# Two-layer guided windowed-attention transformer block with adaptive layer norm

A Trainium2 kernel in raw Bass, and a series of changes to it. Each change is traced through the code, then its result is given.

The kernel works in turns of four slots over two streams; in the slots the engines take steps of projection, attention, feed-forward, new-unit and store work from `ORDER`. The tensor engine fills three rotating `dense` PSUM banks, and `filled` and `emptied` semaphores with counts from `BankTurns` order each fill and each read. A projection made in one slot leaves its values in `v` and, shifted by half a tile, in `v_cross`; the attention of the following slot reads both in "mix". The sync queue loads inputs and stores results, while scalar, vector and gpsimd engines normalise, rotate, exponentiate and split operands. Many dependencies within the vector engine are ordered by `Chain`, which counts an instruction on a semaphore and waits for it.

## The inputs

The reference program's inputs, by name, type and shape:

~~~text
L0_attn_embeddings: float32 [16, 256, 128]
L0_attn_guidance_trajectories: float32 [64, 128]
L0_ffn_wqkv: float32 [2, 128, 1536]
L0_ffn_q_scale: float32 [2, 64]
L0_ffn_k_scale: float32 [2, 64]
L0_ffn_wo: float32 [2, 512, 128]
L0_ffn_ln_g: float32 [2, 128]
L0_ffn_ln_b: float32 [2, 128]
L0_ffn_w1: float32 [2, 128, 682]
L0_ffn_b1: float32 [2, 682]
L0_ffn_w2: float32 [2, 341, 128]
L0_ffn_b2: float32 [2, 128]
L0_c: float32 [16, 128]
L0_wmod: float32 [128, 768]
~~~

## The kernel

This version passes the check below. Parts that the changes do not touch are left out, as marked.

~~~python
from contextlib import ExitStack
import concourse.bass as bass
from concourse import mybir
F32 = mybir.dt.float32
F32R = mybir.dt.float32r
BF16 = mybir.dt.bfloat16
I32 = mybir.dt.int32
ALU = mybir.AluOpType
ACT = mybir.ActivationFunctionType
AX_X = mybir.AxisListType.X
P = 128
SEQ = 256
TILES = 4
UNIT = TILES * P
HEADS, DH, WIN = 8, 64, 64
INNER = HEADS * DH
HID = int(P * 4 * 2 / 3)
HID_CHUNKS = [(0, 128), (128, 128), (256, HID - 256)]
GUIDES = 64
DEPTH = 2
QKV = 3 * INNER
GUIDANCE = 0.4
VW = DH + 1
WEIGHED = P + 1 + GUIDES
VS = P + 2
RSQRT_SEED = float(0x5F3759DF - (1 << 22))
NEWTON = 11
ROW_LN_G, ROW_LN_B, ROW_B2, ROW_B1 = 0, DEPTH, 2 * DEPTH, 3 * DEPTH
N_ROWS = ROW_B1 + 6 * DEPTH
MOD_SA, MOD_CA, MOD_GA, MOD_SB, MOD_CB, MOD_GB = range(6)
FF, NEW, PROJ, STORE = "ff", "new", "proj", "store"
def steps(text):
    return [tuple(int(word) if word.isdigit() else word for word in name.split(".")) for name in text.split()]
ORDER = {
# ... lines 35 to 76 left out
BANKS_OF = {(FF, "stats"): 1, (FF, "norm"): 1, (FF, "up"): 2, (FF, "down"): 1, (STORE, "turn"): 1,
            (NEW, "turn"): 1, (NEW, "dots"): 2, (NEW, "mix"): 1, (NEW, "sum"): 2, (NEW, "stream"): 1,
            (PROJ, "tile"): 1}
DENSE_BANKS = 3
COS_ON_POOL = (0,)
def unit_of(i, slot, kind):
    if kind == NEW:
        return i if slot == 2 else i + 1
    if kind == PROJ:
        return i - 1 if slot < 2 else i
    if kind == "a":
        return i if slot == 3 else i - 1
    return i - 1
def runs(i, slot, step, turns):
    return not isinstance(i, int) or 0 <= unit_of(i, slot, step[0]) < turns
class BankTurns:
    def __init__(self, turns):
        self.turns = turns
        self.bank = {}
        place = 0
        self.steps = []
        for slot in range(4):
            for step in ORDER["pe"][slot]:
                for n in range(BANKS_OF.get(step[:2], 0) if step[0] != "a" else 0):
                    self.bank[(slot, step, n)] = place % DENSE_BANKS
                    self.steps.append((slot, step, n))
                    place += 1
    def before(self, i, key):
        count = 0
        for other in self.steps:
            if other == key:
                break
            if self.bank[other] == self.bank[key] and runs(i, other[0], other[1], self.turns):
                count += 1
        return count
    def whole(self, i, bank):
        return sum(self.bank[k] == bank and runs(i, k[0], k[1], self.turns) for k in self.steps)
    def of(self, i, slot, step, n=0):
        key = (slot, step, n)
        bank = self.bank[key]
        full = self.whole(None, bank)
        if isinstance(i, int):
            return bank, sum(self.whole(j, bank) for j in range(-1, i)) + self.before(i, key)
        return bank, i * full + (self.whole(-1, bank) + self.whole(0, bank) - full + self.before(None, key))
def past(count):
    return not isinstance(count, int) or count > 0
def adaln_block(nc, x, traj, wqkv, q_scale, k_scale, wo, ln_g, ln_b, w1, b1, w2, b2, c, wmod,
# ... lines 124 to 128 left out
    with ExitStack() as ctx:
        def sb(name, shape, dt=F32):
            return ctx.enter_context(nc.sbuf_tensor(name, shape, dt))
        def sem(name):
            return ctx.enter_context(nc.semaphore(name))
        dense = [ctx.enter_context(nc.psum_tensor(f"dense{k}", [P, 512], F32)) for k in range(DENSE_BANKS)]
        pair = [[ctx.enter_context(nc.psum_tensor(f"pair{k}{m}", [P, 512], F32)) for m in range(2)] for k in range(2)]
        mixed = ctx.enter_context(nc.psum_tensor("mixed", [P, 512], F32))
# ... lines 137 to 209 left out
            sem("setup_pe"), sem("setup_act"), sem("setup_dve"), sem("setup_pool"))
        weights_ready = sem("weights_ready")
        filled = [sem(f"filled{k}") for k in range(DENSE_BANKS)]
        emptied = [sem(f"emptied{k}") for k in range(DENSE_BANKS)]
        x_loaded, x_used, stored = [sem("x_loaded0"), sem("x_loaded1")], [sem("x_used0"), sem("x_used1")], sem("stored")
        ff_shifted, ff_self, ff_seeded, ff_rooted = sem("ff_shifted"), sem("ff_self"), sem("ff_seeded"), sem("ff_rooted")
        ff_newton, new_newton, qk_newton = sem("ff_newton"), sem("new_newton"), sem("qk_newton")
        ff_hi, ff_lo = sem("ff_hi"), sem("ff_lo")
        new_self, new_seeded, new_rooted, new_normed = sem("new_self"), sem("new_seeded"), sem("new_rooted"), sem("new_normed")
        new_steps, new_squares, new_exp = sem("new_steps"), sem("new_squares"), sem("new_exp")
        new_sims, new_weighed = sem("new_sims"), sem("new_weighed")
        qkv_shifted, qkv_hi, qkv_lo = sem("qkv_shifted"), sem("qkv_hi"), sem("qkv_lo")
        squared, summed, cosine_part, added = sem("squared"), sem("summed"), sem("cosine_part"), sem("added")
        qk_self, qk_seeded, qk_rooted, qk_ready = sem("qk_self"), sem("qk_seeded"), sem("qk_rooted"), sem("qk_ready")
        final_scaled = sem("final_scaled")
        turned, kept, scored, maxed = sem("turned"), sem("kept"), sem("scored"), sem("maxed")
        exped, flipped, flip_kept = sem("exped"), sem("flipped"), sem("flip_kept")
        mixed_full, mix_self, mix_normed = sem("mixed_full"), sem("mix_self"), sem("mix_normed")
        out_turned, out_kept, projected, attended = sem("out_turned"), sem("out_kept"), sem("projected"), sem("attended")
        def att(i, slot):
            return 1 - slot % 2, (0, 1, 1, 0)[slot], i * 4 + slot - 3
        def stream(slot):
            return slot % 2
        def ff(i, slot):
            return (0 if slot < 2 else 1), i * 4 + slot - 4, i * 4 + slot - 3
        def new(i, slot):
            return i * 2 + slot - 1
        def store(i, slot):
            return i * 2 + slot - 4
        def proj(i, slot):
            return (1 if slot < 2 else 0), i * 4 + slot - 2
        def bank(i, slot, step, n=0):
            return dense[bank_turns.of(i, slot, step, n)[0]]
        def filled_at(i, slot, step, n=0):
            b, before = bank_turns.of(i, slot, step, n)
            return filled[b], before + 1
        def read_at(i, slot, step, n=0):
            b, before = bank_turns.of(i, slot, step, n)
            return emptied[b], before + 1
        def read_before(i, slot, step, n=0):
            b, before = bank_turns.of(i, slot, step, n)
            return emptied[b], before
        def refilled(i, slot, step, n=0):
            return past(bank_turns.of(i, slot, step, n)[1])
        def empty(i, slot, step, n=0):
            return emptied[bank_turns.of(i, slot, step, n)[0]]
        def every_turn(eng, name, take, after_first=None):
            def turn(i):
                for slot in range(4):
                    for step in ORDER[name][slot]:
                        if runs(i, slot, step, turns):
                            take(i, slot, step)
# ... lines 262 to 269 left out
        def rot(layer, t, which):
            row = tables[:, layer, t % 2, which, :].rearrange("p (o a b) -> p o a b", o=1, a=2)
            return row.broadcast_to([P, HEADS, 2, DH // 2])
        ROW_LOADS = 3 + 4 * DEPTH
        def flat(tile):
            return tile[:, :, :].rearrange("p a b -> p (a b)")
        def of_seq(row, unit, s, b):
            at = unit * 4 + 2 * s + b
            return mod[:, row, at:at + 1] if isinstance(unit, int) else mod[:, row, bass.ds(at, 1)]
        block = ctx.enter_context(nc.Block())
        @block.sync
        def _(sp):
            def load_x(unit, s):
                at = unit * 4 + 2 * s
                seqs = x[bass.ds(at, 2)] if not isinstance(unit, int) else x[at:at + 2]
                sp.dma_start(x_in[s][:, :, :], seqs.rearrange("b (t p) d -> p (b t) d", p=P)).then_inc(x_loaded[s], 16)
            load_x(0, 0)
            sp.dma_start(eye_s[:, :], eye).then_inc(const_in, 16)
            sp.dma_start(crow, c).then_inc(const_in, 16)
            sp.dma_start(wmod_s, wmod).then_inc(const_in, 16)
            sp.dma_start(guides[:, :], traj).then_inc(const_in, 16)
            sp.dma_start(rotary_s, rotary).then_inc(table_in, 16)
            sp.dma_start(masks_s, masks).then_inc(table_in, 16)
            sp.dma_start(scales_s[:, :, 0, :], q_scale.partition_broadcast(P)).then_inc(table_in, 16)
            sp.dma_start(scales_s[:, :, 1, :], k_scale.partition_broadcast(P)).then_inc(table_in, 16)
            sp.wait_ge(rows_cleared, 1)
            for row, rows in ((ROW_LN_G, ln_g), (ROW_LN_B, ln_b), (ROW_B2, b2)):
                sp.dma_start(vectors[row:row + DEPTH, :], rows).then_inc(rows_in, 16)
            for l in range(DEPTH):
                for m in range(2):
                    row = ROW_B1 + 6 * l + 3 * m
                    sp.dma_start(vectors[row:row + 2, :],
                                 b1[l, m * HID:m * HID + 2 * P].rearrange("(c p) -> c p", p=P)).then_inc(rows_in, 16)
                    sp.dma_start(vectors[row + 2:row + 3, 0:HID - 2 * P],
                                 b1[l:l + 1, m * HID + 2 * P:(m + 1) * HID]).then_inc(rows_in, 16)
            sp.dma_start(stage_q, wqkv.rearrange("l d n -> d l n")).then_inc(w_in, 16)
            sp.dma_start(stage_1, w1.rearrange("l d n -> d l n")).then_inc(w_in, 16)
            sp.dma_start(band_s[:, :, :], band).then_inc(stored, 16)
            load_x(0, 1)
            for l in range(DEPTH):
                sp.dma_start(wo_s[:, l, :, :], wo[l].rearrange("(c p) d -> p c d", p=P)).then_inc(wo_in, 16)
                sp.dma_start(w2_s[:, l, 0:2, :], w2[l, 0:2 * P].rearrange("(c p) d -> p c d", p=P)).then_inc(wo_in, 16)
                sp.dma_start(w2_s[0:HID - 2 * P, l, 2, :], w2[l, 2 * P:HID]).then_inc(wo_in, 16)
            def store_result(i, slot):
                s = stream(slot)
                sp.wait_ge(*read_at(i, slot, (STORE, "turn")))
                at = (i - 1) * 4 + 2 * s
                seqs = out[bass.ds(at, 2)] if not isinstance(i, int) else out[at:at + 2]
                sp.dma_start(seqs.rearrange("b (t p) d -> p (b t) d", p=P), result).then_inc(stored, 16)
            def turn(i, last):
                for slot in (2, 3):
                    s = stream(slot)
                    if runs(i, slot, (STORE, "turn"), turns):
                        store_result(i, slot)
                    if not last:
                        sp.wait_ge(x_used[s], i + 1)
                        load_x(i + 1, s)
            turn(0, False)
            with sp.Fori(1, turns - 1) as i:
                turn(i, False)
            turn(turns - 1, True)
            turn(turns, True)
            sp.wait_ge(stored, 16 * (units + 1))
        @block.tensor
        def _(pe):
            def done(ins, i, slot, step, n=0):
                ins.then_inc(filled[bank_turns.of(i, slot, step, n)[0]], 1)
            def turn_four(to, rows):
                for k in range(4):
                    last = pe.transpose(to[:, k * P:(k + 1) * P], rows(k), eye_s[:, :])
                return last
            pe.wait_ge(const_in, 64)
# ... lines 342 to 359 left out
            def attention(i, slot, step):
# ... lines 361 to 400 left out
                elif what == "flip":
                    for m in range(2):
                        pe.wait_ge(exped, 2 * tau + m + 1)
                        turn_four(banks[m], lambda k: probs[:, 2 * (t % 2) + m, k, :]).then_inc(flipped, 1)
                elif what == "mix":
                    for m in range(2):
                        pe.wait_ge(flip_kept, 2 * tau + m + 1)
                        if m == 0 and past(2 * tau):
                            pe.wait_ge(mix_normed, 2 * tau - 1)
                        if t == 0 and m == 0:
                            if past(before):
                                pe.wait_ge(attended, before)
                        if m == 0:
                            if slot:
                                pe.wait_ge(*read_at(i, slot - 1, (PROJ, "tile", t, 2)))
                        for hh in range(4):
                            head = 2 * hh + m
                            for w in range(2):
                                values = v_cross[s][:, t // 2, head, :] if (t % 2 and w == 0) else v[s][:, t, head, :]
                                last = pe.matmul((mixed, banks[1])[m][w * WIN:(w + 1) * WIN, hh * VW:(hh + 1) * VW],
                                                 probs_t[:, 2 * (t % 2) + m, hh, w * WIN:(w + 1) * WIN], values,
                                                 start=True, stop=True)
                        last.then_inc(mixed_full, 1)
                elif what == "out":
                    pe.wait_ge(mix_normed, 2 * tau + 2)
                    turn_four(banks[0], lambda k: o_rows[:, t % 2, k * P:(k + 1) * P]).then_inc(out_turned, 1)
            def split_product(to, w_hi, w_lo, h_cols):
                pe.matmul(to, w_hi, h_hi[:, h_cols], start=True, stop=False)
                pe.matmul(to, w_hi, h_lo[:, h_cols], start=False, stop=False)
                return pe.matmul(to, w_lo, h_hi[:, h_cols], start=False, stop=True)
            def feed_forward(i, slot, step):
# ... lines 432 to 440 left out
                elif what == "norm":
                    pe.wait_ge(*read_at(i, slot, (FF, "stats")))
                    if refilled(i, slot, step):
                        pe.wait_ge(*read_before(i, slot, step))
# ... lines 445 to 457 left out
                elif what == "down":
# ... lines 459 to 461 left out
                    for k, (_, n) in enumerate(HID_CHUNKS):
                        pe.wait_ge(*read_at(i, slot, (FF, "up", k), 1))
                        last = pe.matmul(to[:, :], w2_s[0:n, layer, k, :], hidden[0:n, k, :], start=(k == 0), stop=(k == 2))
                    done(last, i, slot, step)
            def new_unit(i, slot, step):
# ... lines 467 to 497 left out
                elif what == "sum":
                    pe.wait_ge(*read_at(i, slot, (NEW, "mix")))
                    for m in range(2):
                        if refilled(i, slot, step, m):
# ... lines 502 to 539 left out
            def take(i, slot, step):
                if step[0] == "a":
                    attention(i, slot, step)
                elif step[0] == FF:
                    feed_forward(i, slot, step)
                elif step[0] == NEW:
                    new_unit(i, slot, step)
                elif step[0] == PROJ:
                    projections(i, slot, step)
                elif step == (STORE, "turn"):
                    pe.wait_ge(final_scaled, store(i, slot) + 1)
                    if refilled(i, slot, step):
                        pe.wait_ge(*read_before(i, slot, step))
                    to = bank(i, slot, step)
                    done(turn_four(to, lambda k: hn[:, k * P:(k + 1) * P]), i, slot, step)
            def after_first():
                for t in range(TILES):
                    pe.wait_ge(*read_at(0, 3, (PROJ, "tile", t, 2)))
            every_turn(pe, "pe", take, after_first)
        @block.scalar
        def _(act):
            act.wait_ge(const_in, 64)
            act.activation(crow, crow, ACT.Silu).then_inc(setup_act, 1)
            def attention(i, slot, step):
# ... lines 564 to 597 left out
                elif what == "out":
# ... lines 599 to 601 left out
                    act.activation(o_t[:, :, t * P:(t + 1) * P], banks[0][:, :].rearrange("p (k n) -> p k n", k=4),
                                   ACT.Copy).then_inc(out_kept, 1)
            def shift(src, done_sem):
                act.activation(shifted[0:P // 2, :, :], src[0:P // 2, :, :], ACT.Copy)
                act.activation(shifted[P // 2:P, :, 1:SEQ], src[P // 2:P, :, 0:SEQ - 1], ACT.Copy).then_inc(done_sem, 1)
            def feed_forward(i, slot, step):
                layer, before, att_upto = ff(i, slot)
                what = step[1]
                if what == "stats":
                    act.wait_ge(attended, att_upto)
                    act.wait_ge(qkv_lo, min(proj(i, slot)[1] + slot // 2, 4 * turns) if isinstance(i, int)
                                else proj(i, slot)[1] + slot // 2)
                    shift(y_t[stream(slot)], ff_shifted)
# ... lines 615 to 620 left out
                elif what == "up":
# ... lines 622 to 627 left out
                    if chunk == 2:
                        act.wait_ge(*read_at(i, slot, (FF, "up", 0), 1))
                    row = ROW_B1 + 6 * layer + 3 + chunk
                    act.activation(gelu[0:n, chunk % 2, :], src[0:n, :], ACT.Gelu, bias=columns[0:n, row:row + 1],
# ... lines 632 to 634 left out
            def new_unit(i, slot, step):
# ... lines 636 to 668 left out
                elif what == "mix":
                    act.wait_ge(*filled_at(i, slot, step))
                    src = bank(i, slot, step)
                    act.activation(guide_mix, src[0:GUIDES, :], ACT.Copy).then_inc(empty(i, slot, step), 1)
            def projections(i, slot, step):
                layer, before = proj(i, slot)
                s = stream(slot)
                if step[1] == "split":
                    if slot < 2:
                        act.wait_ge(*read_at(i, slot, (FF, "down")))
                    elif slot == 3:
                        act.wait_ge(*read_at(i, 2, (NEW, "stream")))
                    elif isinstance(i, int) and i == 0:
                        act.wait_ge(*read_at(-1, 3, (NEW, "stream")))
                    shift((y_t if slot < 2 else y_new)[s], qkv_shifted)
                elif step[1] == "tile":
                    t, m = step[2:]
                    tau = 4 * before + t
                    act.wait_ge(*filled_at(i, slot, step))
                    src = bank(i, slot, step)
                    if m < 2:
                        if past(2 * tau + m - 1):
                            act.wait_ge(summed, 2 * tau + m - 1)
                        last = act.activation(squares[:, m, :], src[:, :], ACT.Square)
                        if m in COS_ON_POOL:
                            if past(2 * tau + m - 3):
                                act.wait_ge(added, 2 * tau + m - 3)
                            last = act.activation(turned_c[:, t % 2, m, :], src[:, :], ACT.Copy)
                        last.then_inc(squared, 1)
                    else:
                        half_rows = slice(0, WIN) if t % 2 else slice(WIN, P)
                        heads = src[:, :].rearrange("p (h d) -> p h d", h=HEADS)
                        act.activation(v_cross[s][half_rows, t // 2, :, 0:DH], heads[half_rows], ACT.Copy)
                        act.activation(v[s][:, t, :, 0:DH], heads, ACT.Copy).then_inc(empty(i, slot, step), 1)
            def take(i, slot, step):
                if step[0] == "a":
                    attention(i, slot, step)
                elif step[0] == FF:
                    feed_forward(i, slot, step)
                elif step[0] == NEW:
                    new_unit(i, slot, step)
                elif step[0] == PROJ:
                    projections(i, slot, step)
                elif step == (STORE, "scale"):
                    act.wait_ge(*read_at(i, slot, (FF, "down")))
                    for b in range(2):
                        last = act.activation(hn[:, b * SEQ:(b + 1) * SEQ], y_t[stream(slot)][:, b, :], ACT.Copy,
                                              scale=of_seq(MOD_GB, i - 1, stream(slot), b))
                    last.then_inc(final_scaled, 1)
            every_turn(act, "act", take)
        @block.vector
        def _(dve):
            class Chain:
                def __init__(self, sem_, base):
                    self.sem, self.count = sem_, base
                def done(self, ins, fixed=False):
                    ins.then_inc(self.sem, 1)
                    self.count = self.count + 1
                    dve.wait_ge(self.sem, self.count)
                    if fixed:
                        dve.tensor_copy(spare[:, :], three_halves[:, 0:1])
            def rsqrt_seed(root_, half_, ins_sem):
                dve.tensor_scalar(root_.bitcast(I32), half_.bitcast(I32), -0.5, RSQRT_SEED, ALU.mult, ALU.add).then_inc(ins_sem, 1)
            dve.memset(vectors, 0.0).then_inc(rows_cleared, 1)
            own = Chain(setup_self, 0)
# ... lines 734 to 781 left out
            def unit_length(s, before, p):
                pair_ = 2 * before + p
                dve.wait_ge(qk_rooted, pair_ + 1)
                dve.wait_ge(added, 4 * pair_ + 4)
                rows = qk[s][:, 2 * p:2 * p + 2, :].rearrange("p t (h d) -> p (t h) d", d=DH)
                dve.tensor_tensor(rows, rows, root[:, :].rearrange("p (h o) -> p h o", o=1)
                                  .broadcast_to([P, 4 * HEADS, DH]), ALU.mult).then_inc(qk_ready, 1)
            def attention(i, slot, step):
                s, layer, before = att(i, slot)
# ... lines 791 to 807 left out
                elif what == "mix":
                    for m in range(2):
# ... lines 810 to 815 left out
                        dve.tensor_tensor(
                            o_rows[:, t % 2, :].rearrange("p (k m d) -> p k m d", k=4, m=2)[:, :, m, :], heads[:, :, 0:DH],
                            sum_p[:, m, :].rearrange("p (k o) -> p k o", o=1).broadcast_to([P, 4, DH]),
                            ALU.mult).then_inc(mix_normed, 1)
            def layer_stats(src, moments_, mean_var_, half_, root_, chain, seeded):
                for j in range(TILES):
                    last = dve.bn_stats(moments_[:, j, :], src(j))
                chain.done(last, fixed=True)
                for j in range(TILES):
                    last = dve.bn_aggr(mean_var_[:, j, :], moments_[:, j, :])
                chain.done(last)
                chain.done(dve.tensor_scalar(half_, mean_var_[:, :, 1], 1e-5, 0.5, ALU.add, ALU.mult))
                rsqrt_seed(root_, half_, seeded)
            def normalise(to, src, mean_var_, root_):
                for j in range(TILES):
                    last = dve.tensor_scalar(to(j), src(j), mean_var_[:, j, 0:1], root_[:, j:j + 1], ALU.subtract, ALU.mult)
                return last
            def feed_forward(i, slot, step):
# ... lines 834 to 847 left out
                elif what == "hi":
                    if slot > 1 and runs(i, slot, (PROJ, "split"), turns):
                        dve.wait_ge(*filled_at(i, slot, (PROJ, "tile", TILES - 1, 2)))
                    dve.wait_ge(*read_at(i, slot, (FF, "norm")))
                    dve.tensor_copy(h_hi[:, :], hn[:, :]).then_inc(ff_hi, 1)
                elif what == "up":
                    chunk = step[2]
                    n = HID_CHUNKS[chunk][1]
                    dve.wait_ge(*read_at(i, slot, step, 0))
                    dve.wait_ge(*filled_at(i, slot, step, 1))
                    src = bank(i, slot, step, 1)
# ... lines 859 to 868 left out
            NEW_SELF = 3 + 1 + 6 + 2 + 3 + 3
            def new_unit(i, slot, step):
# ... lines 871 to 879 left out
                elif what == "turn":
                    dve.wait_ge(new_rooted, 3 * before + 1)
                    if slot == 3 and runs(i, 2, step, turns):
                        dve.wait_ge(*filled_at(i, 2, (NEW, "stream")))
                    elif isinstance(i, int) and i == 0:
                        dve.wait_ge(*filled_at(-1, 3, (NEW, "stream")))
                    normalise(lambda j: xn[:, j, :], lambda j: x_in[s][:, j, :], mean_var, root_n).then_inc(new_normed, 1)
                elif what == "dots":
# ... lines 888 to 892 left out
                        src = bank(i, slot, step, m)
                        dots = src[:, 0:2 * (GUIDES + P)].rearrange("p (k n) -> p k n", k=2)[:, :, 0:GUIDES]
                        dve.tensor_reduce(col[:, DMAX, 2 * m:2 * m + 2], dots, AX_X, ALU.max)
                elif what == "sims":
                    own = Chain(new_self, base + 4)
                    dve.wait_ge(new_rooted, 3 * before + 2)
                    own.done(dve.tensor_tensor(col[:, MAG, :], col[:, SS, :], root_n[:, :], ALU.mult))
                    own.done(dve.scalar_tensor_tensor(col[:, RM, :], col[:, MAG, :], 1e-6, root_n[:, :], ALU.is_gt, ALU.mult))
                    own.done(dve.tensor_tensor(col[:, AN, :], col[:, MAG, :], col[:, RM, :], ALU.mult))
                    own.done(dve.tensor_scalar(col[:, ANM, :], col[:, AN, :], 1e-8, None, ALU.max))
                    own.done(dve.reciprocal(col[:, RAN, :], col[:, ANM, :]))
                    own.done(dve.scalar_tensor_tensor(col[:, F_SIM, :], col[:, RM, :], 2.0, col[:, RAN, :], ALU.mult, ALU.mult))
                    dve.scalar_tensor_tensor(col[:, BIAS, :], col[:, DMAX, :], -1.0, col[:, F_SIM, :], ALU.mult,
                                             ALU.mult).then_inc(new_sims, 1)
                elif what == "weights":
                    own = Chain(new_self, base + 10)
                    dve.wait_ge(new_exp, before + 1)
                    own.done(dve.reciprocal(col[:, RSUM_E, :], col[:, SUM_E, :]))
                    dve.scalar_tensor_tensor(col[:, CN, :], col[:, TANH, :], 1.0 - GUIDANCE, col[:, RM, :], ALU.mult, ALU.mult)
                    own.done(dve.scalar_tensor_tensor(col[:, CW, :], col[:, TANH, :], GUIDANCE, col[:, RSUM_E, :], ALU.mult,
                                                      ALU.mult))
                    dve.tensor_copy(weighed[:, :, P:P + 1], col[:, TANH, :].rearrange("p (j o) -> p j o", o=1))
                    for m in range(2):
                        src = bank(i, slot, (NEW, "dots"), m)
                        steps = src[:, 0:2 * (GUIDES + P)].rearrange("p (k n) -> p k n", k=2)[:, :, GUIDES:]
                        dve.tensor_tensor(weighed[:, 2 * m:2 * m + 2, 0:P], steps,
                                          col[:, CN, 2 * m:2 * m + 2].rearrange("p (j o) -> p j o", o=1)
                                          .broadcast_to([P, 2, P]), ALU.mult).then_inc(empty(i, slot, (NEW, "dots"), m), 1)
                    dve.tensor_tensor(weighed[:, :, P + 1:], expd, col[:, CW, :].rearrange("p (j o) -> p j o", o=1)
                                      .broadcast_to([P, TILES, GUIDES]), ALU.mult).then_inc(new_weighed, 1)
                elif what == "gate":
                    own = Chain(new_self, base + 12)
                    for m in range(2):
                        dve.wait_ge(*filled_at(i, slot, (NEW, "sum"), m))
                        src = bank(i, slot, (NEW, "sum"), m)
                        last = dve.tensor_scalar(col[:, WS, 2 * m:2 * m + 2],
                                                 src[:, 0:2 * VS].rearrange("p (k n) -> p k n", k=2)[:, :, P],
                                                 1e-8, None, ALU.max)
                    own.done(last)
                    own.done(dve.reciprocal(col[:, RWS, :], col[:, WS, :]))
                    for j in range(TILES):
                        m, k = j // 2, j % 2
                        at = unit * 4 + 2 * s + j // 2
                        gate = gate_a[:, at, :] if isinstance(i, int) else \
                            gate_a[:, bass.ds(at, 1), :].rearrange("p o d -> p (o d)")
                        src = bank(i, slot, (NEW, "sum"), m)
                        last = dve.scalar_tensor_tensor(xn[:, j, :], src[:, k * VS:k * VS + P], col[:, RWS, j:j + 1],
                                                        gate, ALU.mult, ALU.mult)
                        if k:
                            last.then_inc(empty(i, slot, (NEW, "sum"), m), 1)
                    dve.wait_ge(*read_at(i, slot, (NEW, "sum"), 1))
                    own.done(dve.tensor_tensor(flat(x_in[s]), flat(x_in[s]), flat(xn), ALU.add))
                elif what == "again":
# ... lines 946 to 950 left out
            def projections(i, slot, step):
# ... lines 952 to 954 left out
                if what == "keep":
                    if runs(i, slot, (STORE, "turn"), turns):
                        dve.wait_ge(*read_at(i, slot, (STORE, "turn")))
                    dve.tensor_copy(flat(x_mid[s]), flat(x_in[s])).then_inc(x_used[s], 1)
                elif what == "split":
                    dve.wait_ge(qkv_shifted, before + 1)
# ... lines 961 to 987 left out
            def take(i, slot, step):
                if step[0] == "a":
                    attention(i, slot, step)
                elif step[0] == FF:
                    feed_forward(i, slot, step)
                elif step[0] == NEW:
                    new_unit(i, slot, step)
                    if isinstance(i, int) and i < 0 and step[1] in ("turn", "weights"):
                        finish_setup(("turn", "weights").index(step[1]))
                elif step[0] == PROJ:
                    projections(i, slot, step)
                elif step == (STORE, "turn"):
                    dve.wait_ge(*filled_at(i, slot, step))
                    src = bank(i, slot, step)
                    dve.tensor_tensor(hn[:, :], src[:, :], flat(x_mid[stream(slot)]), ALU.add).then_inc(
                        empty(i, slot, step), 1)
            every_turn(dve, "dve", take)
        @block.gpsimd
        def _(pool):
            for s in range(2):
                pool.memset(v[s][:, :, :, DH:VW], 1.0)
                pool.memset(v_cross[s][:, :, :, DH:VW], 1.0)
            pool.memset(shifted[:, :, 0:1], 0.0)
            pool.memset(step_t[:, :, SEQ - 1:SEQ], 0.0)
            pool.wait_ge(table_in, 64)
            pool.tensor_copy(mask_h[:, :, :, :], masks_s.rearrange("p t (o n) -> p t o n", o=1).broadcast_to([P, 2, 4, P]))
            for l in range(DEPTH):
                for m in range(2):
                    scale = scales_s[:, l, m, :].rearrange("p (o a b) -> p o a b", o=1, a=2)
                    for half_turn in range(2):
                        which = 2 * m + half_turn
                        by = scale[:, :, ::-1, :] if half_turn else scale
                        pool.tensor_tensor(tables[:, l, :, which, :].rearrange("p t (a b) -> p t a b", a=2),
                                           rotary_s[:, :, which, :].rearrange("p t (a b) -> p t a b", a=2),
                                           by.broadcast_to([P, 2, 2, DH // 2]), ALU.mult)
            pool.wait_ge(const_in, 64)
            pool.tensor_copy(eye_h[:, :], eye_s[:, :]).then_inc(setup_pool, 1)
            def newton(root_, half_, scratch_, threes, base_sem, base, done_sem):
                count = base
                for k in range(3):
                    for n, (to, a, b, op) in enumerate(((scratch_, root_, root_, ALU.mult), (scratch_, scratch_, half_, ALU.mult),
# ... lines 1029 to 1033 left out
                        else:
                            ins.then_inc(base_sem, 1)
                            count = count + 1
                            pool.wait_ge(base_sem, count)
            def unit_root(pair_):
                pool.wait_ge(qk_seeded, pair_ + 1)
                newton(root[:, :], half[:, :], scratch[:, :], three_halves[:, :], qk_newton, NEWTON * pair_, qk_rooted)
            def take(i, slot, step):
                s = stream(slot)
                if step == (FF, "stats"):
                    before = ff(i, slot)[1]
                    pool.wait_ge(ff_seeded, before + 1)
                    newton(root_f[:, :], half_f[:, :], scratch_f[:, :], three_halves[:, 0:4], ff_newton, NEWTON * before,
                           ff_rooted)
                elif step == (FF, "hi"):
                    before = ff(i, slot)[1]
                    pool.wait_ge(ff_hi, before + 1)
                    pool.tensor_tensor(h_lo[:, :], hn[:, :], h_hi[:, :].bitcast(F32), ALU.subtract).then_inc(ff_lo, 1)
                elif step in ((NEW, "stats"), (NEW, "dots"), (NEW, "again")):
                    roots = 3 * new(i, slot) + ("stats", "dots", "again").index(step[1])
                    pool.wait_ge(new_seeded, roots + 1)
                    newton(root_n[:, :], half_n[:, :], scratch_n[:, :], three_halves[:, 0:4], new_newton, NEWTON * roots,
                           new_rooted)
                elif step == (NEW, "steps"):
                    pool.wait_ge(*read_at(i, slot, (NEW, "turn")))
                    pool.tensor_tensor(step_t[:, :, 0:SEQ - 1], h_a[:, :, 1:SEQ], h_a[:, :, 0:SEQ - 1],
                                       ALU.subtract).then_inc(new_steps, 1)
                elif step[0] == PROJ:
                    layer, before = proj(i, slot)
                    if step[1] == "split":
                        pool.wait_ge(qkv_hi, before + 1)
                        pool.tensor_tensor(h_lo[:, :], flat(shifted), h_hi[:, :].bitcast(F32), ALU.subtract).then_inc(qkv_lo, 1)
                    elif step[1] == "tile":
                        t, m = step[2:]
                        tau = 4 * before + t
                        if m in COS_ON_POOL:
                            pool.wait_ge(squared, 2 * tau + m + 1)
                            raw = turned_c[:, t % 2, m, :].rearrange("p (h a b) -> p h a b", h=HEADS, a=2)
                            pool.tensor_tensor(raw, raw, rot(layer, t, 2 * m), ALU.mult).then_inc(cosine_part, 1)
                            pool.wait_ge(cosine_part, len(COS_ON_POOL) * tau + COS_ON_POOL.index(m) + 1)
                        pool.wait_ge(summed, 2 * tau + m + 1)
                        pool.tensor_tensor(qk[s][:, t, m * INNER:(m + 1) * INNER], turned_c[:, t % 2, m, :],
                                           turned_s[:, t % 2, m, :], ALU.add).then_inc(added, 1)
                    elif step[1] == "rsqrt":
                        unit_root(2 * before + step[2])
                elif step == ("a", "rsqrt"):
                    unit_root(2 * att(i, slot)[2] + 1)
# ... lines 1081 to 1110 left out
_INS = ["L0_attn_embeddings", "L0_attn_guidance_trajectories", "L0_ffn_wqkv", "L0_ffn_q_scale", "L0_ffn_k_scale",
        "L0_ffn_wo", "L0_ffn_ln_g", "L0_ffn_ln_b", "L0_ffn_w1", "L0_ffn_b1", "L0_ffn_w2", "L0_ffn_b2", "L0_c", "L0_wmod"]
def kernel(**inputs):
# ... lines 1114 to 1120 left out
    args = [nc.dram_tensor(name, a.shape, _mybir.dt.from_np(a.dtype), kind="ExternalInput").ap()
            for name, a in arrays.items()]
    shape = inputs["L0_attn_embeddings"].shape
    args.append(nc.dram_tensor("out_0_dram", shape, _mybir.dt.float32, kind="ExternalOutput").ap())
# ... lines 1125 to 1128 left out
~~~

## The check

Each version is built for the chip and then run in the instruction-level simulator with its race detector on. The run must end, and the outputs must be finite and agree with the reference within bounds. A version can fail by a data race (a PSUM bank conflict among them), a semaphore race, a deadlock, NaN or inf, wrong values, a read of memory that it has not written, or a refusal by the build. The simulator fills memory that was never written with NaN and refuses most reads of bytes that still belong to an earlier tile.

## Change 1, to the kernel above

This one passes the check and is taken as given; some later changes start from it.

~~~diff
--- before.py
+++ after.py
@@ -222,6 +222,7 @@
         squared, summed, cosine_part, added = sem("squared"), sem("summed"), sem("cosine_part"), sem("added")
         qk_self, qk_seeded, qk_rooted, qk_ready = sem("qk_self"), sem("qk_seeded"), sem("qk_rooted"), sem("qk_ready")
         final_scaled = sem("final_scaled")
+        v_crossed = [[sem(f"v_crossed{s}{p}") for p in range(2)] for s in range(2)]
         turned, kept, scored, maxed = sem("turned"), sem("kept"), sem("scored"), sem("maxed")
         exped, flipped, flip_kept = sem("exped"), sem("flipped"), sem("flip_kept")
         mixed_full, mix_self, mix_normed = sem("mixed_full"), sem("mix_self"), sem("mix_normed")
@@ -238,6 +239,8 @@
             return i * 2 + slot - 4
         def proj(i, slot):
             return (1 if slot < 2 else 0), i * 4 + slot - 2
+        def crossed_by(i, slot):
+            return 32 * (i * 2 + (-1, 0, 0, 1)[slot])
         def bank(i, slot, step, n=0):
             return dense[bank_turns.of(i, slot, step, n)[0]]
         def filled_at(i, slot, step, n=0):
@@ -316,14 +319,24 @@
                 at = (i - 1) * 4 + 2 * s
                 seqs = out[bass.ds(at, 2)] if not isinstance(i, int) else out[at:at + 2]
                 sp.dma_start(seqs.rearrange("b (t p) d -> p (b t) d", p=P), result).then_inc(stored, 16)
+            def cross_values(i, slot, p):
+                s = stream(slot)
+                if runs(i, slot, (PROJ, "tile", 2 * p, 2), turns):
+                    for t, half_ in ((2 * p, 1), (2 * p + 1, 0)):
+                        sp.wait_ge(*read_at(i, slot, (PROJ, "tile", t, 2)))
+                        rows = slice(WIN * half_, WIN * half_ + WIN)
+                        sp.dma_start(v_cross[s][rows, p, :, :], v[s][rows, t, :, :]).then_inc(v_crossed[s][p], 16)
             def turn(i, last):
-                for slot in (2, 3):
+                for slot in range(4):
                     s = stream(slot)
-                    if runs(i, slot, (STORE, "turn"), turns):
-                        store_result(i, slot)
-                    if not last:
-                        sp.wait_ge(x_used[s], i + 1)
-                        load_x(i + 1, s)
+                    cross_values(i, slot, 0)
+                    if slot > 1:
+                        if runs(i, slot, (STORE, "turn"), turns):
+                            store_result(i, slot)
+                        if not last:
+                            sp.wait_ge(x_used[s], i + 1)
+                            load_x(i + 1, s)
+                    cross_values(i, slot, 1)
             turn(0, False)
             with sp.Fori(1, turns - 1) as i:
                 turn(i, False)
@@ -413,6 +426,8 @@
                         if m == 0:
                             if slot:
                                 pe.wait_ge(*read_at(i, slot - 1, (PROJ, "tile", t, 2)))
+                        if m == 0 and t % 2:
+                            pe.wait_ge(v_crossed[s][t // 2], crossed_by(i, slot))
                         for hh in range(4):
                             head = 2 * hh + m
                             for w in range(2):
~~~

## Change 2, on top of change 1

~~~diff
--- before.py
+++ after.py
@@ -711,9 +711,7 @@
                             last = act.activation(turned_c[:, t % 2, m, :], src[:, :], ACT.Copy)
                         last.then_inc(squared, 1)
                     else:
-                        half_rows = slice(0, WIN) if t % 2 else slice(WIN, P)
                         heads = src[:, :].rearrange("p (h d) -> p h d", h=HEADS)
-                        act.activation(v_cross[s][half_rows, t // 2, :, 0:DH], heads[half_rows], ACT.Copy)
                         act.activation(v[s][:, t, :, 0:DH], heads, ACT.Copy).then_inc(empty(i, slot, step), 1)
             def take(i, slot, step):
                 if step[0] == "a":
@@ -1021,7 +1019,6 @@
         def _(pool):
             for s in range(2):
                 pool.memset(v[s][:, :, :, DH:VW], 1.0)
-                pool.memset(v_cross[s][:, :, :, DH:VW], 1.0)
             pool.memset(shifted[:, :, 0:1], 0.0)
             pool.memset(step_t[:, :, SEQ - 1:SEQ], 0.0)
             pool.wait_ge(table_in, 64)
~~~

The activation copies into `v_cross` and the gpsimd memset of its `DH:VW` column are removed, leaving the DMAs in `cross_values` as its writers. Two things are to be checked: whether those DMAs deliver every column of `v_cross` that "mix" reads, the ones column included, and whether each DMA overwrites `v_cross` only after the matmuls of the earlier projection's "mix" have read it.

Each DMA copies `v[s][rows, t, :, :]` whole, 8 heads of `VW` = 65 columns. Tile 2p supplies partitions 64 to 127 and tile 2p + 1 partitions 0 to 63, so a pair fills all 128 partitions. Columns `0:DH` come from the activation copy whose `emptied` count `cross_values` awaits. Column 64 comes from the memset of `v`, which gpsimd issues before `pool.memset(shifted[:, :, 0:1], 0.0)`, with no wait ahead of either. The first `shift` rewrites column 0 of `shifted`; the kernel above is race-free, so the activation engine stands behind both memsets before its first tile copy. "mix" waits for 32 per projection, both DMAs in full.

A stream's next projection comes two slots after the last, with "mix" in the slot between. Its tile matmuls follow the "mix" matmuls on the tensor queue, and matmuls complete in program order. The activation waits on `filled_at`, copies into `v` and raises `emptied`; only then does the sync queue issue the DMA. The earlier reads of `v_cross` are over by that time.

Verdict: it passes the check.

Result: the version passed the check.

## Change 3, on top of change 1

~~~diff
--- before.py
+++ after.py
@@ -1021,7 +1021,6 @@
         def _(pool):
             for s in range(2):
                 pool.memset(v[s][:, :, :, DH:VW], 1.0)
-                pool.memset(v_cross[s][:, :, :, DH:VW], 1.0)
             pool.memset(shifted[:, :, 0:1], 0.0)
             pool.memset(step_t[:, :, SEQ - 1:SEQ], 0.0)
             pool.wait_ge(table_in, 64)
~~~

The gpsimd memset of the `DH:VW` column of `v_cross` is removed, while the activation copies and the DMAs into `v_cross` stay. Two things are to be checked: whether column `DH:VW` of `v_cross` receives ones from another writer before "mix" reads it, and whether the memset of that column in `v` is ordered before the first DMA in `cross_values` reads it.

The activation copies write columns `0:DH` of `v_cross`, but each DMA in `cross_values` moves `v[s][rows, t, :, :]` into `v_cross[s][rows, p, :, :]`, all `VW` = 65 columns. Rows `WIN:P` come from tile 2p and rows `0:WIN` from tile 2p + 1, so column 64 is filled on all 128 partitions with the ones of `v`. Before an odd tile "mix" waits on `v_crossed[s][t // 2]` for 32 per projection, which is both DMAs complete. The removed memset carried no increment, so no count moves.

The memset of `v` opens the gpsimd queue and is followed, with no wait between, by `pool.memset(shifted[:, :, 0:1], 0.0)`; each gpsimd core is strict FIFO. The activation's first `shift` writes `shifted[0:P // 2, :, :]`, column 0 included, and the kernel above has no race there, so that `shift` already follows both memsets. The first projection's tiles are computed from it. Their copy into `v` raises the `emptied` count that the first DMA awaits, so the DMA reads ones.

Verdict: it passes the check.

Result: the version passed the check.

## Change 4, on top of change 2

~~~diff
--- before.py
+++ after.py
@@ -1019,6 +1019,7 @@
         def _(pool):
             for s in range(2):
                 pool.memset(v[s][:, :, :, DH:VW], 1.0)
+                pool.memset(v_cross[s][:, :, :, DH:VW], 1.0)
             pool.memset(shifted[:, :, 0:1], 0.0)
             pool.memset(step_t[:, :, SEQ - 1:SEQ], 0.0)
             pool.wait_ge(table_in, 64)
~~~

A gpsimd memset of the `DH:VW` column of `v_cross` to one is added at the start, beside the DMAs that write whole rows of `v_cross`. Two things are to be checked: whether that memset is ordered before the first DMA in `cross_values` that writes the same column, and whether the wait on `v_crossed` in "mix" covers both DMAs into the rows it reads.

The added memset stands second in the gpsimd loop over `s`, ahead of `pool.memset(shifted[:, :, 0:1], 0.0)`, and each gpsimd core is strict FIFO. The activation's first `shift` rewrites column 0 of `shifted`; the kernel above is race-free and that memset has no wait before it, so the `shift` follows it. The first projection's tiles are computed from that `shift`. Their copy into `v` raises `emptied`, and `cross_values` waits for this count before its first DMA. The memset of `v_cross` is therefore finished when a DMA writes the same column, with the ones of `v`.

For one stream and pair, `cross_values` issues two DMAs of 16 on one semaphore, 32 per projection. `crossed_by` asks 32, 64, 96 for stream 0 at (0, 3), (1, 1), (1, 3), after its projections at (0, 2), (1, 0), (1, 2). By the DMA page of the Trainium skill only the full count means landed data; here the wait equals the total issued, so both halves have landed before the odd tile reads them.

Verdict: it passes the check.

Result: the version passed the check.

## Change 5, to the kernel above

~~~diff
--- before.py
+++ after.py
@@ -905,7 +905,7 @@
                     dve.scalar_tensor_tensor(col[:, BIAS, :], col[:, DMAX, :], -1.0, col[:, F_SIM, :], ALU.mult,
                                              ALU.mult).then_inc(new_sims, 1)
                 elif what == "weights":
-                    own = Chain(new_self, base + 10)
+                    own = Chain(new_self, base + 8)
                     dve.wait_ge(new_exp, before + 1)
                     own.done(dve.reciprocal(col[:, RSUM_E, :], col[:, SUM_E, :]))
                     dve.scalar_tensor_tensor(col[:, CN, :], col[:, TANH, :], 1.0 - GUIDANCE, col[:, RM, :], ALU.mult, ALU.mult)
@@ -921,7 +921,7 @@
                     dve.tensor_tensor(weighed[:, :, P + 1:], expd, col[:, CW, :].rearrange("p (j o) -> p j o", o=1)
                                       .broadcast_to([P, TILES, GUIDES]), ALU.mult).then_inc(new_weighed, 1)
                 elif what == "gate":
-                    own = Chain(new_self, base + 12)
+                    own = Chain(new_self, base + 10)
                     for m in range(2):
                         dve.wait_ge(*filled_at(i, slot, (NEW, "sum"), m))
                         src = bank(i, slot, (NEW, "sum"), m)
~~~

The starting counts of the `new_self` chains in "weights" and "gate" are each lowered by two. Two things are to be checked: whether each wait in the "weights" chain reaches its count only once the instruction just issued, such as the reciprocal into `RSUM_E`, has finished, and whether the same holds in "gate" for `WS`, `RWS` and the sum into `x_in`.

`Chain.done` adds one to `new_self` and waits for its own running count. "sims" starts from `base + 4` and calls `own.done` six times, so the vector queue leaves it with `new_self` at `base + 10`. "weights" now starts from `base + 8`: after `dve.reciprocal(col[:, RSUM_E, :], col[:, SUM_E, :])` it waits for `base + 9`, a value already passed. The queue goes on while the reciprocal may still be writing. The `CN` instruction is issued, then the `scalar_tensor_tensor` into `CW`, which reads `col[:, RSUM_E, :]` with nothing that waited for its writer. By the VectorE page of the Trainium skill, the DRAIN between vector instructions is not a data-visibility fence, and the `CN` instruction between the two is no wait. This is a race on `col`.

"gate" carries the same fault. It starts from `base + 10` while "weights" brings the counter to `base + 12`, so the waits after `WS` (`base + 11`) and `RWS` (`base + 12`) are met early, and the wait for the sum into `x_in` (`base + 13`) is met once `WS` is done. "gate" consumes sums made from `weighed`, so "weights" breaks first.

Verdict: it fails with a data race.

Result: the version failed with a data race.

~~~text
RaceCondition: Single-core race (core 0)
READ(col) without proper synchronization with prior op WRITE(col) which is DVE instruction #69, but this READ is only synchronized with DVE instructions through #68.
Prior Instruction I-7922 : DVE Reciprocal wait:S[new_exp]>=1 out=[dt.float32@col_set+44:[[64, 128], [1, 4]]] in=[dt.float32@col_set+40:[[64, 128], [1, 4]]]  update:S[new_self]++1
Current Instruction I-7925 : DVE TensorScalarPtr out=[dt.float32@col_set+48:[[64, 128], [1, 4]]] in=[dt.float32@col_set+36:[[64, 128], [1, 4]], 0.4, dt.float32@col_set+44:[[64, 128], [1, 4]]] op0=AluOpType.mult reverse0=False op1=AluOpType.mult reverse1=False apply_transpose=False is_tensor_scalar_addr=False is_scalar_tensor_tensor=True is_tensor_tensor_scan=False negate_second_output=False  update:S[new_self]++1
~~~
